# Expert output accumulation: where the output bias enters the PSUM sums, the accumulation flags, and the waits of the final add

A Trainium2 kernel in raw Bass, reviewed for correctness before it was run.

## The reference

~~~python
import numpy as np
import jax
import jax.numpy as jnp
def _softmax(x, axis=-1):
    return jax.nn.softmax(x, axis=axis)
def _gelu(x):
    return jax.nn.gelu(x, approximate=True)
def _silu(x):
    return jax.nn.silu(x)
def _sigmoid(x):
    return jax.nn.sigmoid(x)
def _layernorm(x, axis=-1, eps=1e-05):
    m = jnp.mean(x, axis=axis, keepdims=True)
    v = jnp.var(x, axis=axis, keepdims=True)
    return (x - m) / jnp.sqrt(v + eps)
def _scatter_add(tgt, idx, src, axis=0):
    return tgt.at[idx].add(src)
def _segment_sum(src, seg, n):
    return jax.ops.segment_sum(src, seg, n)
kernel_name = 'mk_perceiver_d1_seqx_r2_9c17eb'
def setup_inputs(seed: int=0):
    np.random.seed(seed)
    _w = jnp.asarray
    def _rec_inputs():
        import jax
        import jax.numpy as jnp
        _rk = jax.random.key(seed)
        x = -0.0002928 + 1 * jax.random.normal(jax.random.fold_in(_rk, 1), (4, 128, 512), jnp.float32)
        _lenS = 128 - jax.random.randint(jax.random.fold_in(_rk, 7), (4,), 0, max(1, 128 // 4) + 1, jnp.int32)
        _lenS2 = 2048 - jax.random.randint(jax.random.fold_in(_rk, 8), (4,), 0, max(1, 2048 // 4) + 1, jnp.int32)
        _ctx_1024P = jax.random.normal(jax.random.fold_in(_rk, 11), (4, 16, 512), jnp.float32)
        _ctx_1024c = jax.random.dirichlet(jax.random.fold_in(_rk, 511), 0.3 * jnp.ones((16,), jnp.float32), (4, 2048))
        _ctx_1024t = jnp.einsum('bsk,bkd->bsd', _ctx_1024c, _ctx_1024P)
        _ctx_1024t = _ctx_1024t * jax.lax.rsqrt(jnp.mean(jnp.square(_ctx_1024t)) + 1e-12) * 0.953939
        ctx_1024 = -1.39393e-06 + 0.999914 * (_ctx_1024t + 0.3 * jax.random.normal(jax.random.fold_in(_rk, 611), (4, 2048, 512), jnp.float32))
        fside_1x1xSxS2_0 = 0.000376506 + 0.999991 * jax.random.normal(jax.random.fold_in(_rk, 12), (1, 1, 128, 2048), jnp.float32)
        return (x, ctx_1024, fside_1x1xSxS2_0)
    x, ctx_1024, fside_1x1xSxS2_0 = _rec_inputs()
    def _L0_xattn_setup():
        import jax, jax.numpy as jnp
        import numpy as np
        NUM_HEADS = 16
        KEY_DEPTH = 512
        def _split_heads(x, h):
            b, l, d = x.shape
            return x.reshape(b, l, h, d // h).transpose(0, 2, 1, 3)
        key = jax.random.key(seed)
        ks = jax.random.split(key, 7)
        B, L, D = (2, 1024, 512)
        scale = 1.0 / np.sqrt(D)
        return {'query_antecedent': jax.random.normal(ks[0], (B, L, D), jnp.float32), 'memory_antecedent': jax.random.normal(ks[1], (B, L, D), jnp.float32), 'bias': jax.random.normal(ks[2], (1, 1, L, L), jnp.float32), 'Wq': jax.random.normal(ks[3], (D, KEY_DEPTH), jnp.float32) * scale, 'Wk': jax.random.normal(ks[4], (D, KEY_DEPTH), jnp.float32) * scale, 'Wv': jax.random.normal(ks[5], (D, KEY_DEPTH), jnp.float32) * scale, 'Wo': jax.random.normal(ks[6], (KEY_DEPTH, D), jnp.float32) * scale}
    _L0_xattn_all = _L0_xattn_setup()
    _L0_xattn_in = {k: v for k, v in _L0_xattn_all.items() if k in ('Wq', 'Wk', 'Wv', 'Wo')}
    del _L0_xattn_all
    def _L0_attn_setup():
        import jax, jax.numpy as jnp
        import numpy as np
        EPS = 1e-06
        def rmsnorm(x, w, eps=EPS):
            return x * jax.lax.rsqrt(jnp.mean(x * x, axis=-1, keepdims=True) + eps) * w
        def bitlinear(x, w, eps=EPS):
            xn = x * jax.lax.rsqrt(jnp.mean(x * x, axis=-1, keepdims=True) + eps)
            s = 127.0 / jnp.clip(jnp.max(jnp.abs(xn), axis=-1, keepdims=True), 1e-05, None)
            xq = xn + jax.lax.stop_gradient(jnp.clip(jnp.round(xn * s), -128.0, 127.0) / s - xn)
            ws = 1.0 / jnp.clip(jnp.mean(jnp.abs(w)), 1e-05, None)
            wq = w + jax.lax.stop_gradient(jnp.clip(jnp.round(w * ws), -1.0, 1.0) / ws - w)
            return xq @ wq.T
        def swish(x):
            return x * jax.nn.sigmoid(x)
        def hgrn_scan(i, f):
            B, L, D = i.shape
            def step(h, xf):
                i_t, f_t = xf
                h = f_t * h + i_t
                return (h, h)
            _, o = jax.lax.scan(step, jnp.zeros((B, D), i.dtype), (i.swapaxes(0, 1), f.swapaxes(0, 1)))
            return o.swapaxes(0, 1)
        B, L, H = (4, 2048, 512)
        I = 1408
        key = jax.random.key(seed)
        ks = jax.random.split(key, 12)
        w = lambda k, o, i_: jax.random.normal(k, (o, i_), jnp.float32) * 0.02
        return {'hidden_states': jax.random.normal(ks[0], (B, L, H), jnp.float32), 'lower_bound': jax.random.uniform(ks[1], (H,), jnp.float32), 'attn_norm_w': jnp.ones((H,), jnp.float32), 'w_i': w(ks[2], H, H), 'w_f': w(ks[3], H, H), 'w_g': w(ks[4], H, H), 'g_norm_w': jnp.ones((H,), jnp.float32), 'w_o': w(ks[5], H, H), 'mlp_norm_w': jnp.ones((H,), jnp.float32), 'w_gate': w(ks[6], 2 * I, H), 'w_down': w(ks[7], H, I)}
    _L0_attn_all = _L0_attn_setup()
    _L0_attn_in = {k: v for k, v in _L0_attn_all.items() if k in ('lower_bound', 'attn_norm_w', 'w_i', 'w_f', 'w_g', 'g_norm_w', 'w_o', 'mlp_norm_w', 'w_gate', 'w_down')}
    del _L0_attn_all
    def _L0_ffn_setup():
        import jax, jax.numpy as jnp
        import numpy as np
        TOP_K = 2
        def _moe(x, Wr, br, W1, b1, W2, b2):
            B, S, D = x.shape
            E = Wr.shape[1]
            xt = x.reshape(-1, D)
            logits = xt @ Wr + br
            top_vals, top_idx = jax.lax.top_k(logits, TOP_K)
            mask = jnp.zeros_like(logits, dtype=bool).at[jnp.arange(xt.shape[0])[:, None], top_idx].set(True)
            sparse_logits = jnp.where(mask, logits, -jnp.inf)
            gate = jax.nn.softmax(sparse_logits, axis=-1)
            h = jax.nn.relu(jnp.einsum('td,edh->teh', xt, W1) + b1)
            y = jnp.einsum('teh,ehd->ted', h, W2) + b2
            out = jnp.einsum('ted,te->td', y, gate)
            return out.reshape(B, S, D)
        key = jax.random.key(seed)
        ks = jax.random.split(key, 5)
        B, S, D, E, H = (2, 1024, 512, 8, 2048)
        scale = 1.0 / np.sqrt(D)
        return {'x': jax.random.normal(ks[0], (B, S, D), dtype=jnp.float32), 'Wr': jax.random.normal(ks[1], (D, E), dtype=jnp.float32) * scale, 'br': jnp.zeros((E,), dtype=jnp.float32), 'W1': jax.random.normal(ks[2], (E, D, H), dtype=jnp.float32) * scale, 'b1': jnp.zeros((E, H), dtype=jnp.float32), 'W2': jax.random.normal(ks[3], (E, H, D), dtype=jnp.float32) * (1.0 / np.sqrt(H)), 'b2': jnp.zeros((E, D), dtype=jnp.float32)}
    _L0_ffn_all = _L0_ffn_setup()
    _L0_ffn_in = {k: v for k, v in _L0_ffn_all.items() if k in ('Wr', 'br', 'W1', 'b1', 'W2', 'b2')}
    del _L0_ffn_all
    return {'x': x, 'ctx_1024': ctx_1024, 'fside_1x1xSxS2_0': fside_1x1xSxS2_0, 'L0_xattn_Wq': _L0_xattn_in['Wq'], 'L0_xattn_Wk': _L0_xattn_in['Wk'], 'L0_xattn_Wv': _L0_xattn_in['Wv'], 'L0_xattn_Wo': _L0_xattn_in['Wo'], 'L0_attn_lower_bound': _L0_attn_in['lower_bound'], 'L0_attn_attn_norm_w': _L0_attn_in['attn_norm_w'], 'L0_attn_w_i': _L0_attn_in['w_i'], 'L0_attn_w_f': _L0_attn_in['w_f'], 'L0_attn_w_g': _L0_attn_in['w_g'], 'L0_attn_g_norm_w': _L0_attn_in['g_norm_w'], 'L0_attn_w_o': _L0_attn_in['w_o'], 'L0_attn_mlp_norm_w': _L0_attn_in['mlp_norm_w'], 'L0_attn_w_gate': _L0_attn_in['w_gate'], 'L0_attn_w_down': _L0_attn_in['w_down'], 'L0_ffn_Wr': _L0_ffn_in['Wr'], 'L0_ffn_br': _L0_ffn_in['br'], 'L0_ffn_W1': _L0_ffn_in['W1'], 'L0_ffn_b1': _L0_ffn_in['b1'], 'L0_ffn_W2': _L0_ffn_in['W2'], 'L0_ffn_b2': _L0_ffn_in['b2']}
def reference(x, ctx_1024, fside_1x1xSxS2_0, L0_xattn_Wq, L0_xattn_Wk, L0_xattn_Wv, L0_xattn_Wo, L0_attn_lower_bound, L0_attn_attn_norm_w, L0_attn_w_i, L0_attn_w_f, L0_attn_w_g, L0_attn_g_norm_w, L0_attn_w_o, L0_attn_mlp_norm_w, L0_attn_w_gate, L0_attn_w_down, L0_ffn_Wr, L0_ffn_br, L0_ffn_W1, L0_ffn_b1, L0_ffn_W2, L0_ffn_b2):
    import jax
    import jax.numpy as jnp
    def _L0_xattn_ref(query_antecedent, memory_antecedent, bias, Wq, Wk, Wv, Wo):
        import jax, jax.numpy as jnp
        import numpy as np
        NUM_HEADS = 16
        KEY_DEPTH = 512
        def _split_heads(x, h):
            b, l, d = x.shape
            return x.reshape(b, l, h, d // h).transpose(0, 2, 1, 3)
        h = NUM_HEADS
        d_head = KEY_DEPTH // h
        q = _split_heads(query_antecedent @ Wq, h) * d_head ** (-0.5)
        k = _split_heads(memory_antecedent @ Wk, h)
        v = _split_heads(memory_antecedent @ Wv, h)
        logits = jnp.einsum('bhqd,bhkd->bhqk', q, k) + bias
        weights = jax.nn.softmax(logits, axis=-1)
        x = jnp.einsum('bhqk,bhkd->bhqd', weights, v)
        b, _, l, d = x.shape
        x = x.transpose(0, 2, 1, 3).reshape(b, l, h * d)
        return x @ Wo
    def _L0_attn_ref(hidden_states, lower_bound, attn_norm_w, w_i, w_f, w_g, g_norm_w, w_o, mlp_norm_w, w_gate, w_down):
        import jax, jax.numpy as jnp
        import numpy as np
        EPS = 1e-06
        def rmsnorm(x, w, eps=EPS):
            return x * jax.lax.rsqrt(jnp.mean(x * x, axis=-1, keepdims=True) + eps) * w
        def bitlinear(x, w, eps=EPS):
            xn = x * jax.lax.rsqrt(jnp.mean(x * x, axis=-1, keepdims=True) + eps)
            s = 127.0 / jnp.clip(jnp.max(jnp.abs(xn), axis=-1, keepdims=True), 1e-05, None)
            xq = xn + jax.lax.stop_gradient(jnp.clip(jnp.round(xn * s), -128.0, 127.0) / s - xn)
            ws = 1.0 / jnp.clip(jnp.mean(jnp.abs(w)), 1e-05, None)
            wq = w + jax.lax.stop_gradient(jnp.clip(jnp.round(w * ws), -1.0, 1.0) / ws - w)
            return xq @ wq.T
        def swish(x):
            return x * jax.nn.sigmoid(x)
        def hgrn_scan(i, f):
            B, L, D = i.shape
            def step(h, xf):
                i_t, f_t = xf
                h = f_t * h + i_t
                return (h, h)
            _, o = jax.lax.scan(step, jnp.zeros((B, D), i.dtype), (i.swapaxes(0, 1), f.swapaxes(0, 1)))
            return o.swapaxes(0, 1)
        B, L, H = (4, 2048, 512)
        I = 1408
        residual = hidden_states
        x = rmsnorm(hidden_states, attn_norm_w)
        i = bitlinear(x, w_i)
        f = jax.nn.sigmoid(bitlinear(x, w_f))
        f = lower_bound + (1.0 - lower_bound) * f
        i = swish(i) * (1.0 - f)
        o = hgrn_scan(i, f)
        g = bitlinear(x, w_g)
        o = rmsnorm(o, g_norm_w) * swish(g)
        o = bitlinear(o, w_o)
        residual = o + residual
        h = rmsnorm(residual, mlp_norm_w)
        y = bitlinear(h, w_gate)
        gate, y = jnp.split(y, 2, axis=-1)
        z = bitlinear(swish(gate) * y, w_down)
        return residual + z
    def _L0_ffn_ref(x, Wr, br, W1, b1, W2, b2):
        import jax, jax.numpy as jnp
        import numpy as np
        TOP_K = 2
        def _moe(x, Wr, br, W1, b1, W2, b2):
            B, S, D = x.shape
            E = Wr.shape[1]
            xt = x.reshape(-1, D)
            logits = xt @ Wr + br
            top_vals, top_idx = jax.lax.top_k(logits, TOP_K)
            mask = jnp.zeros_like(logits, dtype=bool).at[jnp.arange(xt.shape[0])[:, None], top_idx].set(True)
            sparse_logits = jnp.where(mask, logits, -jnp.inf)
            gate = jax.nn.softmax(sparse_logits, axis=-1)
            h = jax.nn.relu(jnp.einsum('td,edh->teh', xt, W1) + b1)
            y = jnp.einsum('teh,ehd->ted', h, W2) + b2
            out = jnp.einsum('ted,te->td', y, gate)
            return out.reshape(B, S, D)
        return _moe(x, Wr, br, W1, b1, W2, b2)
    x = x + _L0_xattn_ref(_layernorm(x, axis=-1), ctx_1024, fside_1x1xSxS2_0, L0_xattn_Wq, L0_xattn_Wk, L0_xattn_Wv, L0_xattn_Wo)
    x = x + _L0_attn_ref(_layernorm(x, axis=-1), L0_attn_lower_bound, L0_attn_attn_norm_w, L0_attn_w_i, L0_attn_w_f, L0_attn_w_g, L0_attn_g_norm_w, L0_attn_w_o, L0_attn_mlp_norm_w, L0_attn_w_gate, L0_attn_w_down)
    x = x + _L0_ffn_ref(_layernorm(x, axis=-1), L0_ffn_Wr, L0_ffn_br, L0_ffn_W1, L0_ffn_b1, L0_ffn_W2, L0_ffn_b2)
    return x
_drawn_inputs = setup_inputs
def setup_inputs(seed=0):
    import zlib
    import numpy as np
    out = dict(_drawn_inputs(seed))
    spreads = {'L0_attn_attn_norm_w': (1.0, 0.2),
     'L0_attn_g_norm_w': (1.0, 0.2),
     'L0_attn_mlp_norm_w': (1.0, 0.2),
     'L0_ffn_br': (0.0, 0.1),
     'L0_ffn_b1': (0.0, 0.35),
     'L0_ffn_b2': (0.0, 0.1)}
    factors = {}
    for name, (base, spread) in spreads.items():
        noise = np.random.default_rng([zlib.crc32(name.encode()), seed]).standard_normal(out[name].shape)
        drawn = base * np.exp(spread * noise) if base else spread * noise
        out[name] = jnp.asarray(drawn.astype(out[name].dtype))
    for name, factor in factors.items():
        out[name] = (out[name] * factor).astype(out[name].dtype)
    return out
~~~

## The kernel before

This version passed the check below.

Parts that the change does not touch are left out, as marked.

~~~python
from contextlib import ExitStack
import concourse.bass as bass
from concourse import mybir
F32 = mybir.dt.float32
F32R = mybir.dt.float32r
BF16 = mybir.dt.bfloat16
I32 = mybir.dt.int32
U32 = mybir.dt.uint32
ALU = mybir.AluOpType
ACT = mybir.ActivationFunctionType
AX = mybir.AxisListType
P = 128
B = 4
D = 512
DT = D // P
KEYS = 2048
HEADS = 16
DH = D // HEADS
QUAD = P // DH
CHUNK = 512
KTILES = KEYS // P
INNER = 1408
IT = INNER // P
CHUNKS = KEYS // CHUNK
BANK = 512
EXPERTS = 8
HID = 2048
HT = HID // P
STACKS = 3
PARTS = 3
SLOTS = 192
FEWER = (P, (P + SLOTS) // 2)
ROUNDS = -(-B * P // SLOTS)
ROUND_MAGIC = 1.5 * 2.0 ** 23
LOWEST = -3.0e38
MATS = ("i", "f", "g", "o", "gate", "down")
COLS = {"i": DT * D, "f": DT * D, "g": DT * D, "o": DT * D, "gate": DT * 2 * INNER, "down": IT * D}
FIRST = {mat: sum(COLS[m] for m in MATS[:i]) for i, mat in enumerate(MATS)}
TERN_COLS = sum(COLS.values())
GROUPS = ((0, 1), (2, 3))
# ... lines 41 to 44 left out
EITHER = "either"
def narrowed(step, columns):
    method, args, named, signal, by = step
    if method is None:
        return step
    return (method, tuple(arg[:, 0:columns] if arg.shape[-1] == SLOTS else arg for arg in args), named, signal, by)
class Queue:
# ... lines 52 to 57 left out
    def wait(self, *marks):
        for mark in marks:
            if mark is None:
                continue
            if isinstance(mark, list):
                self.wait(*mark)
                continue
            signal, count = mark
            if self.waited.get(id(signal), 0) < count:
                self.waited[id(signal)] = count
                self.steps.append((None, (signal, count), None, None, 0))
    def quiet(self, method, *args, **named):
        self.steps.append((method, args, named, None, 0))
    def begin_either(self):
# ... lines 72 to 80 left out
    def dma(self, signal, method, *args, **named):
        self.steps.append((method, args, named, signal, 16))
        signal.count += 16
        return (signal, signal.count)
    def last(self):
        return (self.done, self.done.count) if self.done.count else None
    def emit_either(self, engine, steps, tokens, widths):
        if not widths:
            self.emit(engine, steps)
            return
        with engine.If_cmp(tokens, widths[0], "IS_LE"):
            self.emit(engine, [narrowed(step, widths[0]) for step in steps])
        with engine.If_cmp(tokens, widths[0], "IS_GT"):
            self.emit_either(engine, steps, tokens, widths[1:])
    def emit(self, engine, steps):
        for method, args, named, signal, by in steps:
            if method is None:
                engine.wait_ge(args[0].sem, args[1])
                continue
            if method is EITHER:
                self.emit_either(engine, args, self.counts[named], FEWER)
                continue
            made = method(*args, **named)
            if signal is not None:
                made.then_inc(signal.sem, by)
    def replay(self, engine, load, counts):
        with ExitStack() as registers:
            self.counts = []
            if self.count_step is None:
                self.emit(engine, self.steps[:self.branch])
            else:
                self.emit(engine, self.steps[:self.count_step])
                for e in range(EXPERTS):
                    self.counts.append(registers.enter_context(engine.register(f"tokens{e}")))
                    engine.reg_load(self.counts[e], counts[0:1, e:e + 1])
                self.emit(engine, self.steps[self.count_step:self.branch])
        with engine.register("fullest") as fullest:
            engine.reg_load(fullest, load)
            with engine.If_cmp(fullest, SLOTS, "IS_GT"):
                self.emit(engine, self.steps[self.branch:self.join])
        self.emit(engine, self.steps[self.join:])
def perceiver_block(nc, a, out, debug=None):
    with ExitStack() as life:
        def sb(name, shape, dt, stack=life):
            return stack.enter_context(nc.sbuf_tensor(name, shape, dt))
        def signal(name):
            return Signal(life.enter_context(nc.semaphore(name)))
        pe, dve, act, pool, sp = nc.tensor, nc.vector, nc.scalar, nc.gpsimd, nc.sync
        T = Queue(signal("tensor_done"))
        V = Queue(signal("vector_done"))
        A = Queue(signal("scalar_done"))
        G = Queue(signal("gpsimd_done"))
        S = Queue(signal("sync_done"))
        psum = life.enter_context(nc.psum_tensor("psum", [P, 8, BANK], F32))
        ident = sb("ident", [P, P], F32)
        identb = sb("identb", [P, P], BF16)
        region_bias = ExitStack()
        biasmap = sb("biasmap", [P, KEYS], F32, region_bias)
        region_bias.close()
        x1 = sb("x1", [P, B, D], F32)
        stats = sb("stats", [P, B, 6], F32)
        meanvar = sb("meanvar", [P, B, 2], F32)
        minus_half = sb("minus_half", [P, B], F32)
        ones = sb("ones", [P, P], F32)
        magic = sb("magic", [P, 2], F32)
        wsum = sb("wsum", [P, 4], F32)
        wmean = sb("wmean", [P, 2, len(MATS)], F32)
        col = sb("col", [P, 48, B], F32)
        names = {}
        def scalars(name):
            names.setdefault(name, len(names))
            assert len(names) <= 48
            return col[:, names[name], :]
        def cols(column, group):
            return column[:, group[0]:group[-1] + 1]
# ... lines 156 to 170 left out
        def layernorm(dst, src, key, after):
            rstd = scalars(key)
            ready = []
            for group in GROUPS:
                for b in group:
                    V.wait(after[b], V.last())
                    m = V.op(dve.bn_stats, stats[:, b, :], src[:, b, :])
                    V.wait(m)
# ... lines 179 to 186 left out
        def transpose_tile(dst, src, bank, after, bank_free, copier):
# ... lines 188 to 191 left out
            copier.wait(m)
            if copier is A:
                return A.op(act.copy, dst, copied)
            return V.op(dve.tensor_copy, dst, copied)
# ... lines 196 to 199 left out
        WSLOTS = 4
# ... lines 201 to 214 left out
        PS = 2 * QUAD
# ... lines 216 to 221 left out
        PTS = 3
# ... lines 223 to 230 left out
        q_parts = nc.dram_tensor("q_parts", (2, D, B * P), F32, kind="Internal").ap()
        ternary_dram = nc.dram_tensor("ternary_weights", (P, TERN_COLS), BF16, kind="Internal").ap()
        attended = nc.dram_tensor("attended", (D, B * P), F32, kind="Internal").ap()
# ... lines 234 to 252 left out
        WORK = (4, 5, 6)
        OUT_BANK = 7
# ... lines 255 to 265 left out
        def project_keys(c, half, ready, tiles=range(DT)):
            for m in tiles:
                w = next_bank()
                T.wait(work_free[w], ready, wk_split)
                for k in range(DT):
                    wh, wl = wk_hi[:, k, m * P:(m + 1) * P], wk_lo[:, k, m * P:(m + 1) * P]
                    T.quiet(pe.matmul, psum[:, w, :], wh, ctx_part[:, half, 0, k, :], start=(k == 0), stop=False)
                    T.quiet(pe.matmul, psum[:, w, :], wh, ctx_part[:, half, 1, k, :], start=False, stop=False)
                    done = T.op(pe.matmul, psum[:, w, :], wl, ctx_part[:, half, 0, k, :], start=False, stop=(k == DT - 1))
                A.wait(done, kT_read[m])
                kT_ready[m, c] = work_free[w] = A.op(act.copy, kT[:, m, c * CHUNK:(c + 1) * CHUNK], psum[:, w, :])
                step()
        def project_values(c, half, tiles=range(CHUNK // P)):
            for t in tiles:
                w, kt = next_bank(), c * (CHUNK // P) + t
                T.wait(work_free[w], wv_split)
                for k in range(DT):
                    ch, cl = ctx_part[:, half, 0, k, t * P:(t + 1) * P], ctx_part[:, half, 1, k, t * P:(t + 1) * P]
                    T.quiet(pe.matmul, psum[:, w, :], ch, wv_hi[:, k, :], start=(k == 0), stop=False)
                    T.quiet(pe.matmul, psum[:, w, :], ch, wv_lo[:, k, :], start=False, stop=False)
                    done = T.op(pe.matmul, psum[:, w, :], cl, wv_hi[:, k, :], start=False, stop=(k == DT - 1))
                if c < CHUNKS - 1:
                    V.wait(done, v_read[kt])
# ... lines 289 to 304 left out
        def load_queries(n, b, g):
            S.wait(q_stored, queries_read[n % 2])
            for block, part in enumerate((0, 0, 1)):
                queries_loaded[n % 2] = S.dma(
                    s_queries[n % 2], sp.dma_start,
                    qstack[block * DH:(block + 1) * DH, n % 2, :, :].bitcast(F32),
                    q_parts[part, g * P:(g + 1) * P, b * P:(b + 1) * P].rearrange("(j d) t -> d j t", d=DH))
        def split_keys(g, free):
            V.wait(free, keys_moved, [kT_ready[g, c] for c in range(CHUNKS)])
# ... lines 314 to 323 left out
        def load_stack(n, g, j, split_done, free=None):
# ... lines 325 to 327 left out
            S.wait(slot_free[(QUAD * (n + 1) + j) % PS] if g == 0 else [stack_read[i], free])
            for block, part, ready in ((0, keys_hi, high), (2, keys_hi, high), (1, keys_lo, low)):
                S.wait(ready)
                stack_loaded[i] = S.dma(s_stack[i], sp.dma_start,
                                        place[block * DH:(block + 1) * DH, :].bitcast(F32),
                                        part[j * DH:(j + 1) * DH, :].bitcast(F32))
            keys_moved.append(stack_loaded[i])
        def scores(n, g, j):
# ... lines 336 to 340 left out
            for half in range(2):
                T.wait(s_free[half])
                for c in range(2 * half, 2 * half + 2):
                    done[half] = T.op(pe.matmul, psum[:, c, :], qstack[0:PARTS * DH, n % 2, j, :],
                                      place[0:PARTS * DH, c * CHUNK:(c + 1) * CHUNK], start=True, stop=True)
            stack_read[i] = queries_read[n % 2] = done[1]
            if g == 0:
# ... lines 348 to 370 left out
        def weighted_values(n, b, g, heads, quarter=None, meanwhile=None, exponentiate=None):
            half = n % 2
            outp = psum[:, OUT_BANK, half * P:(half + 1) * P]
            def turn_tile(kt):
# ... lines 375 to 383 left out
                q.wait(done, probT_read[r])
                if q is A:
                    work_free[w] = A.op(act.copy, probT[:, r, :], psum[:, w, :])
                else:
# ... lines 388 to 416 left out
            def finish(direct=None):
                multiply(KTILES - 2)
                product = multiply(KTILES - 1)
                V.wait(rT_ready[0], product, attended_stored[half])
                dst = oT[:, half, :] if direct is None else direct
                m = rT_read[0] = out_read[half] = V.op(dve.tensor_tensor, dst, outp, rT[:, :], ALU.mult)
                if direct is not None:
                    return
                S.wait(m)
                attended_stored[half] = S.dma(s_attended[half], sp.dma_start,
                                              attended[g * P:(g + 1) * P, b * P:(b + 1) * P], oT[:, half, :])
            for kt in range(KTILES) if quarter is None else range(STARTS[quarter], STARTS[quarter + 1]):
                if kt == KTILES - 2 and exponentiate:
                    result = exponentiate(negated)
                turn_tile(kt)
                if kt in STARTS and meanwhile:
                    negated = meanwhile()
                if kt >= 2:
# ... lines 435 to 450 left out
        STARTS = (0, 4, 8, 12, KTILES)
        AT_ONCE = (3,)
# ... lines 453 to 458 left out
        def ternary_steps(mats, size):
# ... lines 460 to 464 left out
            def load():
                S.wait(slot_free)
                for mat in mats:
                    source = rows(a[weights_raw[mat]])
                    at = (first[mat] + 1) * size
                    mark["raw"] = S.dma(s_raw, sp.dma_start,
                                        prob_flat[:, at:at + COLS[mat]].rearrange("p (k n) -> p k n",
                                                                                  n=source.shape[2]), source)
            def add_up(mat, part, parts):
                width = COLS[mat] // parts
                at = (first[mat] + 1) * size + part * width
                V.wait(mark["raw"])
                column = mats.index(mat) * parts + part
                mark["sum"] = V.op(dve.tensor_reduce, wsum[:, column:column + 1], prob_flat[:, at:at + width], AX.X,
                                   ALU.add, apply_absolute_value=True)
            def mean(parts):
                w, count, those = next_bank(), len(mats), slice(MATS.index(mats[0]), MATS.index(mats[-1]) + 1)
                T.wait(mark["sum"], work_free[w])
                m = T.op(pe.matmul, psum[:, w, 0:count * parts], ones[:, :], wsum[:, 0:count * parts], start=True,
                         stop=True)
                V.wait(m)
                m = work_free[w] = V.op(dve.tensor_reduce, wmean[:, 0, those],
# ... lines 487 to 501 left out
            def finish_piece(p):
                A.wait(mark[p], A.last())
                mark["made"] = A.op(act.activation, result(p), raw(p), ACT.Identity, bias=magic[:, 1:2], scale=1.0)
            def store():
# ... lines 506 to 508 left out
                ternary_stored = S.dma(
                    s_ternary, sp.dma_start,
                    ternary_dram[:, FIRST[mats[0]]:FIRST[mats[0]] + n * size].rearrange("p (n s) -> p n s", n=n),
                    prob_flat[:, 0:n * size].rearrange("p (n s) -> p n s", n=n).bitcast(BF16)[:, :, 0:size])
                slot_free = [[ternary_stored, V.last(), A.last()]] * PS
            nothing = lambda: None
            parts = COLS[mats[0]] // (2 * INNER) or 1
            steps = [load] + [nothing] * 5
            steps += [lambda mat=mat, part=part: add_up(mat, part, parts) for mat in mats for part in range(parts)]
            steps += [nothing, lambda: mean(parts)]
            for p in range(len(pieces) + 1):
# ... lines 520 to 527 left out
        WINDOWS = {1: (("i", "f", "g", "o"), DT * D), 2: (("gate",), INNER), 3: (("down",), INNER)}
# ... lines 529 to 633 left out
        s_ternary_in = signal("ternary_in")
        S.wait(ctx_read[0], ctx_read[1], stack_read, T.last(), ternary_stored)
        tern_loaded = S.dma(s_ternary_in, sp.dma_start, ternary[:, :], ternary_dram)
        x1_ready = []
# ... lines 638 to 652 left out
        add_attention(B - 1)
        attention_over = [q.last() for q in (T, V, A, G)]
        region_2 = ExitStack()
        sb("place_of_ternary", [P, TERN_COLS], BF16, region_2)
# ... lines 657 to 686 left out
        def squares(key, src, width, marks):
            ready = []
            for group in GROUPS:
                for b in group:
                    A.wait(marks[b], A.last())
                    m = A.op(act.activation, junk[:, 0:width], src(b), ACT.Square,
                             accum_out=scalars(key)[:, b:b + 1])
# ... lines 694 to 696 left out
        def quantize(key, src, dst, width, marks, known=None):
# ... lines 698 to 708 left out
            for b in range(0 if known else B):
                V.wait(marks[b])
                peaks.append(V.op(dve.tensor_reduce, peak[:, b:b + 1], src(b), AX.X, ALU.max,
                                  apply_absolute_value=True))
            rounded, steps = [], []
            for group in GROUPS:
                part = lambda column: cols(column, group)
                V.wait([peaks[b] for b in group], rn[group[0]])
                m = V.op(dve.tensor_tensor, part(peak), part(peak), part(scalars(key + "_rn")), ALU.mult)
                V.wait(m)
                m = V.op(dve.tensor_scalar, part(quantum), part(peak), 1e-5, 1.0 / 127.0, ALU.max, ALU.mult)
                steps.append(m)
                V.wait(m)
                m = V.op(dve.reciprocal, part(factor), part(quantum))
                V.wait(m)
                m = V.op(dve.tensor_tensor, part(factor), part(factor), part(scalars(key + "_rn")), ALU.mult)
                A.wait(m)
                rounded += [A.op(act.activation, src(b), src(b), ACT.Identity, bias=magic[:, 0:1],
# ... lines 727 to 732 left out
        def turn_integers(dst, src, tiles, marks):
            done = []
            for b in range(B):
                copied = []
                for k0 in range(0, tiles, 4):
# ... lines 738 to 746 left out
                    args = (dst[:, k0:ks[-1] + 1, b * P:(b + 1) * P],
                            half[:, 0:len(ks) * P].rearrange("p (k t) -> p k t", t=P))
                    m = bank_free[w] = (V.op(dve.tensor_copy, *args) if q is V else A.op(act.copy, *args))
                    copied.append(m)
                done.append(copied)
# ... lines 752 to 780 left out
        def recur(c, gated):
            V.wait(*gated)
            m = V.op(dve.scalar_tensor_tensor, scan[:, 0, c, :], scan[:, 1, c, :], 1.0, scan[:, 0, c, :],
                     ALU.subtract, ALU.mult, reverse0=True)
            V.wait(m)
            for b in range(B):
# ... lines 787 to 869 left out
        def z_sums(b):
            A.wait(z_ready[b], A.last())
            squared = A.op(act.activation, junk[:, 0:INNER], z[:, b, :], ACT.Square,
                           accum_out=scalars("qz_rn")[:, b:b + 1])
            V.wait(z_ready[b])
            z_known.append((squared, V.op(dve.tensor_reduce, scalars("qz_peak")[:, b:b + 1], z[:, b, :], AX.X,
                                          ALU.max, apply_absolute_value=True)))
        z_known = []
        for b in range(B):
# ... lines 879 to 918 left out
        x1_ready = x2_ready
        phase2_over = [q.last() for q in (T, V, A, G)]
        wslot += [sb(f"wslot{i}", [P, DT * HID], F32) for i in range(2, WSLOTS)]
        xm = sb("xm", [P, B, D], F32)
# ... lines 923 to 930 left out
        b1 = sb("b1", [P, EXPERTS, HT], F32)
        b2 = sb("b2", [EXPERTS, D], F32)
        iota_e = sb("iota_e", [P, EXPERTS], F32)
        iota_s = sb("iota_s", [P, SLOTS], F32)
# ... lines 935 to 942 left out
        gate = sb("gate", [P, B, EXPERTS], F32)
        gateT = sb("gateT", [EXPERTS, B * P], F32)
        chosen = sb("chosen", [P, B, EXPERTS], F32)
        chosenb = sb("chosenb", [P, B, EXPERTS], BF16)
# ... lines 947 to 950 left out
        picked = sb("picked", [P, 2, DT, SLOTS], F32)
        pickT = sb("pickT", [P, 2, B * P], F32R)
        slot_gate = sb("slot_gate", [P, 2, 2], F32)
        yT = sb("yT", [P, DT, SLOTS], F32)
        y_hi = sb("y_hi", [P, 2, D], F32R)
        y_lo = sb("y_lo", [P, 2, D], F32R)
        STILES = [(st, min(P, SLOTS - st * P)) for st in range(-(-SLOTS // P))]
# ... lines 958 to 973 left out
        S.dma(s_route, sp.dma_start, b1[:, :, :], a["b1_t"])
        route_loaded = S.dma(s_route, sp.dma_start, b2[:, :], a["b2"])
        loads[0, 1] = expert_loads(1)
        G.wait(phase2_over)
        A.wait(phase2_over)
        V.wait(phase2_over)
        G.op(pool.iota, iota_e[:, :], [[1, EXPERTS]], base=0, channel_multiplier=0,
             allow_small_or_imprecise_dtypes=True)
        G.op(pool.iota, iota_s[:, :], [[1, SLOTS]], base=1, channel_multiplier=0,
             allow_small_or_imprecise_dtypes=True)
        m = G.op(pool.memset, onesb[:, :], 1.0)
        G.wait(m)
        route_constants = G.op(pool.affine_select, out=before[:, :], in_=onesb[:, :], compare_op=ALU.is_gt, fill=0.0,
                               base=0, pattern=[[1, P]], channel_multiplier=-1)
        OUT = range(4)
        RING = (4, 5, 6, 7)
# ... lines 990 to 997 left out
        for b in range(B + 1):
# ... lines 999 to 1003 left out
            if b:
                T.wait(xmT_ready[b - 1], route_loaded, bank_free[logit_bank])
                for k in range(DT):
                    m = T.op(pe.matmul, psum[:, logit_bank, (b - 1) * EXPERTS:b * EXPERTS],
# ... lines 1008 to 1046 left out
        V.wait(m)
        for b in range(B):
            m = V.op(dve.scalar_tensor_tensor, gate[:, b, :], onehot[:, b, 1, :], gates2[:, b, 3:4], gate[:, b, :],
                     ALU.mult, ALU.add)
        gate_ready = m
        w = ring()
        T.wait(chosen_ready, bank_free[w])
        for b in range(B):
            for earlier in range(b):
                T.quiet(pe.matmul, psum[:, w, b * EXPERTS:(b + 1) * EXPERTS], onesb[:, :], chosenb[:, earlier, :],
                        start=(earlier == 0), stop=False)
            T.quiet(pe.matmul, psum[:, w, b * EXPERTS:(b + 1) * EXPERTS], before[:, :], chosenb[:, b, :],
                    start=(b == 0), stop=True)
        for b in range(B):
            m = T.op(pe.matmul, psum[:, w, B * EXPERTS:(B + 1) * EXPERTS], onesb[:, :], chosenb[:, b, :],
                     start=(b == 0), stop=(b == B - 1))
        V.wait(m)
        m = V.op(dve.scalar_tensor_tensor, place[:, :, :].rearrange("p b e -> p (b e)"), psum[:, w, 0:B * EXPERTS],
                 1.0, chosen[:, :, :].rearrange("p b e -> p (b e)"), ALU.add, ALU.mult)
        place_ready = m
        V.op(dve.tensor_copy, counts[:, :], psum[:, w, B * EXPERTS:(B + 1) * EXPERTS])
        load_ready = bank_free[w] = V.op(dve.tensor_reduce, load[:, :], psum[:, w, B * EXPERTS:(B + 1) * EXPERTS],
                                         AX.X, ALU.max)
        w = ring()
        T.wait(gate_ready, bank_free[w])
        for b in range(B):
            m = T.op(pe.transpose, psum[0:EXPERTS, w, b * P:(b + 1) * P], gate[:, b, :], ident[:, :])
        A.wait(m)
        gateT_ready = bank_free[w] = A.op(act.copy, gateT[:, :], psum[0:EXPERTS, w, :])
        class Last:
            pick = [None, None]
            picked = [None, None]
            pickT = slot_gate = hidden = yT = y = None
        def gather(pair, r, half):
            for b in range(B):
                for i in range(2):
                    V.wait(place_ready, Last.pick[half])
                    e = 2 * pair + i
                    picks = V.op(dve.tensor_scalar, pick[:, half, b, i, :], iota_s[:, :], float(r * SLOTS),
                                 place[:, b, e:e + 1], ALU.add, ALU.is_equal)
            for k in range(DT):
                w = ring()
                T.wait(picks, xm_ready, bank_free[w])
                for b in range(B):
                    for part in (xm_hi, xm_lo):
                        m = T.op(pe.matmul, psum[:, w, 0:2 * SLOTS], part[:, b, k * P:(k + 1) * P],
                                 pick[:, half, b, :, :].rearrange("p i s -> p (i s)"),
                                 start=(b == 0 and part is xm_hi), stop=(b == B - 1 and part is xm_lo))
                A.wait(m, Last.picked)
                m = bank_free[w] = A.op(act.copy, picked[:, :, k, :],
                                        psum[:, w, 0:2 * SLOTS].rearrange("p (i s) -> p i s", i=2))
            return m
        def hidden_layer(e, i, slot_mark, gathered, r, turn_output):
            slot, loaded = slot_mark
            if r == 0:
                T.begin_either()
            w1 = wslot[slot][:, :].rearrange("p (k n) -> p k n", k=DT)
            marks = []
            for h in range(HT):
                if h == HT - 3:
                    if r == 0:
                        T.end_either(e)
                    gated = turn_output()
                    if r == 0:
                        T.begin_either()
                w = ring()
                T.wait(loaded, gathered, bank_free[w])
# ... lines 1114 to 1116 left out
                if h % 2:
                    A.wait(m, Last.hidden)
                    m2 = A.op(act.activation, hidden[:, h, :], psum[:, w, 0:SLOTS], ACT.Relu, bias=b1[:, e, h:h + 1])
                else:
                    V.wait(m, Last.hidden)
                    m2 = V.op(dve.tensor_scalar, hidden[:, h, :], psum[:, w, 0:SLOTS], b1[:, e, h:h + 1], 0.0,
                              ALU.add, ALU.max)
                bank_free[w] = m2
                marks.append(m2)
            w_free[slot] = Last.picked[i] = m
            if r == 0:
                T.end_either(e)
            return marks, gated
        def output_layer(slot_mark, hidden_ready, e, r):
            slot, loaded = slot_mark
            if r == 0:
                T.begin_either()
            w2 = wslot[slot][:, :].rearrange("p (h n) -> p h n", h=HT)
            for k in range(DT):
                w = ring()
                T.wait(loaded, bank_free[w])
                for h in range(HT):
                    T.wait(hidden_ready[h])
                    m = T.op(pe.matmul, psum[:, w, 0:SLOTS], w2[:, h, k * P:(k + 1) * P], hidden[:, h, :],
                             start=(h == 0), stop=(h == HT - 1))
                q = A if k % 2 else V
                q.wait(m, Last.yT)
                out_mark = bank_free[w] = (A.op(act.copy, yT[:, k, :], psum[:, w, 0:SLOTS]) if q is A else
                                           V.op(dve.tensor_copy, yT[:, k, :], psum[:, w, 0:SLOTS]))
            w_free[slot] = Last.hidden = m
            if r == 0:
                T.end_either(e)
            return [V.last(), A.last()]
        first_scatter = [True]
        def slot_tables(e, i, half):
            for st, rows_ in STILES:
                w = ring()
                T.wait(bank_free[w])
                for b in range(B):
                    m = T.op(pe.transpose, psum[0:rows_, w, b * P:(b + 1) * P],
                             pick[:, half, b, i, st * P:st * P + rows_].bitcast(F32), ident[:, :])
                V.wait(m, Last.pickT)
                bank_free[w] = V.op(dve.tensor_copy, pickT[0:rows_, st, :], psum[0:rows_, w, :])
            w = ring()
            T.wait(gate_ready, bank_free[w])
            for st, rows_ in STILES:
                for b in range(B):
                    m = T.op(pe.matmul, psum[0:rows_, w, st:st + 1],
                             pick[:, half, b, i, st * P:st * P + rows_].bitcast(F32), gate[:, b, e:e + 1],
                             start=(b == 0), stop=(b == B - 1))
            Last.pick[half] = m
            V.wait(m, Last.slot_gate)
            for st, rows_ in STILES:
                m = bank_free[w] = V.op(dve.tensor_copy, slot_gate[0:rows_, st, i:i + 1], psum[0:rows_, w, st:st + 1])
            return m
        def turn_output(i, yT_ready, tables):
            for st, rows_ in STILES:
                w = ring()
                T.wait(yT_ready, bank_free[w])
                for k in range(DT):
                    m = Last.yT = T.op(pe.transpose, psum[0:rows_, w, k * P:(k + 1) * P],
                                       yT[:, k, st * P:st * P + rows_], ident[:, :])
                A.wait(m, tables, Last.y)
                m = A.op(act.activation, y_hi[0:rows_, st, :], psum[0:rows_, w, :], ACT.Copy,
                         scale=slot_gate[0:rows_, st, i:i + 1])
                V.wait(m, Last.y)
                m = bank_free[w] = V.op(dve.scalar_tensor_tensor, y_lo[0:rows_, st, :], psum[0:rows_, w, :],
                                        slot_gate[0:rows_, st, i:i + 1], y_hi[0:rows_, st, :].bitcast(F32),
                                        ALU.mult, ALU.subtract)
            Last.slot_gate = m
            return m
        def scatter(gated):
            T.wait(gated)
            for b in OUT:
                T.wait(bank_free[b])
                for st, rows_ in STILES:
                    for part in (y_hi, y_lo):
                        m = T.op(pe.matmul, psum[:, b, :], pickT[0:rows_, st, b * P:(b + 1) * P],
                                 part[0:rows_, st, :], start=(first_scatter[0] and st == 0 and part is y_hi),
                                 stop=False, skip_group_check=True)
            first_scatter[0] = False
            Last.y = Last.pickT = m
        def experts_round(r, preloaded):
            waiting = None
            for pair in range(EXPERTS // 2):
                half = pair % 2
                gathered = gather(pair, r, half)
                for i in range(2):
                    e = 2 * pair + i
                    w1_mark, w2_mark = preloaded.pop((r, e)) if (r, e) in preloaded else expert_loads(e)
                    hidden_ready, gated = hidden_layer(e, i, w1_mark, gathered, r,
                                                       lambda: turn_output(*waiting) if waiting else None)
                    if waiting:
                        scatter(gated)
                    tables = slot_tables(e, i, half)
                    yT_ready = output_layer(w2_mark, hidden_ready, e, r)
                    if e + 2 < EXPERTS:
                        preloaded[r, e + 2] = expert_loads(e + 2)
                    waiting = (i, yT_ready, tables)
            scatter(turn_output(*waiting))
        T.wait(load_ready)
        T.count_step = len(T.steps)
        experts_round(0, loads)
        everyone = (T, V, A, G, S)
        state = [q.last() for q in (T, V, A, G)]
        known = {q: dict(q.waited) for q in everyone}
        for q, name in zip(everyone, ("tensor", "vector", "scalar", "gpsimd", "sync")):
            q.wait(load_ready)
            q.branch = len(q.steps)
            known[q] = dict(q.waited)
            q.done = signal(name + "_extra_done")
        s_w = [signal(f"extra_weights{i}_in") for i in range(WSLOTS)]
        saved_bank_free = dict(bank_free)
        for r in range(1, ROUNDS):
            loads = {(r, 0): expert_loads(0), (r, 1): expert_loads(1)}
            experts_round(r, loads)
        for q, name in zip(everyone, ("tensor", "vector", "scalar", "gpsimd", "sync")):
            q.join = len(q.steps)
            q.waited = known[q]
            q.done = signal(name + "_end_done")
        T.wait(gateT_ready, route_loaded)
        out_ready = []
        for b in OUT:
            m = T.op(pe.matmul, psum[:, b, :], gateT[:, b * P:(b + 1) * P], b2[:, :], start=False, stop=True,
                     skip_group_check=True)
            V.wait(m)
            out_ready.append(V.op(dve.tensor_tensor, x1[:, b, :], psum[:, b, :], x1[:, b, :], ALU.add))
        s_out = signal("out_stored")
        for b in range(B):
            S.wait(out_ready[b])
            stored = S.dma(s_out, sp.dma_start, out[b], x1[:, b, :])
        S.wait(stored)
        block = life.enter_context(nc.Block())
        @block.tensor
        def _(engine):
            T.replay(engine, load[0:1, 0:1], counts)
        @block.vector
        def _(engine):
            V.replay(engine, load[0:1, 0:1], counts)
        @block.scalar
        def _(engine):
            A.replay(engine, load[0:1, 0:1], counts)
        @block.gpsimd
        def _(engine):
            G.replay(engine, load[0:1, 0:1], counts)
        @block.sync
        def _(engine):
            S.replay(engine, load[0:1, 0:1], counts)
def lay_out(i):
    import numpy as np
    c = lambda t: np.ascontiguousarray(np.asarray(t))
    return {
        "x": c(i["x"]), "ctx_t": c(np.asarray(i["ctx_1024"]).transpose(0, 2, 1)),
        "bias": c(np.asarray(i["fside_1x1xSxS2_0"]).reshape(P, KEYS)),
        "wq": c(i["L0_xattn_Wq"]), "wk": c(i["L0_xattn_Wk"]), "wv": c(i["L0_xattn_Wv"]), "wo": c(i["L0_xattn_Wo"]),
        "attn_norm": c(i["L0_attn_attn_norm_w"]), "g_norm": c(i["L0_attn_g_norm_w"]),
        "mlp_norm": c(i["L0_attn_mlp_norm_w"]), "lower": c(np.asarray(i["L0_attn_lower_bound"]).reshape(DT, P).T),
        "wr": c(i["L0_ffn_Wr"]), "br": c(i["L0_ffn_br"]), "w1": c(i["L0_ffn_W1"]), "w2": c(i["L0_ffn_W2"]),
        "b1_t": c(np.asarray(i["L0_ffn_b1"]).reshape(EXPERTS, HT, P).transpose(2, 0, 1)), "b2": c(i["L0_ffn_b2"]),
        "w_i_t": c(np.asarray(i["L0_attn_w_i"]).T), "w_f_t": c(np.asarray(i["L0_attn_w_f"]).T),
        "w_g_t": c(np.asarray(i["L0_attn_w_g"]).T), "w_o_t": c(np.asarray(i["L0_attn_w_o"]).T),
        "w_gate_t": c(np.asarray(i["L0_attn_w_gate"]).T), "w_down_t": c(np.asarray(i["L0_attn_w_down"]).T),
    }
def kernel(**inputs):
    import concourse.bacc as bacc
    from concourse.bass_utils import run_bass_kernel_spmd
    nc = bacc.Bacc("TRN2", target_bir_lowering=False, num_devices=1, dynamic_dma_scratch_size=1024)
    arrays = {f"in_{name}": t for name, t in lay_out(inputs).items()}
    args = {name[3:]: nc.dram_tensor(name, t.shape, mybir.dt.from_np(t.dtype), kind="ExternalInput").ap()
            for name, t in arrays.items()}
    out = nc.dram_tensor("out_x", (B, P, D), F32, kind="ExternalOutput").ap()
    perceiver_block(nc, args, out)
    return run_bass_kernel_spmd(nc, [arrays], core_ids=[0]).results[0]["out_x"]
~~~

## The change

The gated output bias `gateT.T @ b2` now opens each of the four output banks before the experts run, with `start=True`. Every scatter matmul then simply accumulates onto it, so the `first_scatter` flag is no longer needed. The tensor engine has no work left after the conditional extra rounds: the vector engine waits on the last scatter into each bank and adds that bank to `x1`. The unused `debug`, `state` and `saved_bank_free` go away.

~~~diff
--- before.py
+++ after.py
@@ -118,9 +118,9 @@
             engine.reg_load(fullest, load)
             with engine.If_cmp(fullest, SLOTS, "IS_GT"):
                 self.emit(engine, self.steps[self.branch:self.join])
         self.emit(engine, self.steps[self.join:])
-def perceiver_block(nc, a, out, debug=None):
+def perceiver_block(nc, a, out):
     with ExitStack() as life:
         def sb(name, shape, dt, stack=life):
             return stack.enter_context(nc.sbuf_tensor(name, shape, dt))
         def signal(name):
@@ -1076,8 +1076,9 @@
         class Last:
             pick = [None, None]
             picked = [None, None]
             pickT = slot_gate = hidden = yT = y = None
+            sums = [None] * B
         def gather(pair, r, half):
             for b in range(B):
                 for i in range(2):
                     V.wait(place_ready, Last.pick[half])
@@ -1146,9 +1147,8 @@
             w_free[slot] = Last.hidden = m
             if r == 0:
                 T.end_either(e)
             return [V.last(), A.last()]
-        first_scatter = [True]
         def slot_tables(e, i, half):
             for st, rows_ in STILES:
                 w = ring()
                 T.wait(bank_free[w])
@@ -1187,15 +1187,12 @@
             return m
         def scatter(gated):
             T.wait(gated)
             for b in OUT:
-                T.wait(bank_free[b])
                 for st, rows_ in STILES:
                     for part in (y_hi, y_lo):
-                        m = T.op(pe.matmul, psum[:, b, :], pickT[0:rows_, st, b * P:(b + 1) * P],
-                                 part[0:rows_, st, :], start=(first_scatter[0] and st == 0 and part is y_hi),
-                                 stop=False, skip_group_check=True)
-            first_scatter[0] = False
+                        m = Last.sums[b] = T.op(pe.matmul, psum[:, b, :], pickT[0:rows_, st, b * P:(b + 1) * P],
+                                                part[0:rows_, st, :], start=False, stop=True, skip_group_check=True)
             Last.y = Last.pickT = m
         def experts_round(r, preloaded):
             waiting = None
             for pair in range(EXPERTS // 2):
@@ -1215,32 +1212,34 @@
                     waiting = (i, yT_ready, tables)
             scatter(turn_output(*waiting))
         T.wait(load_ready)
         T.count_step = len(T.steps)
+        T.wait(gateT_ready, route_loaded)
+        for b in OUT:
+            T.wait(bank_free[b])
+            T.quiet(pe.matmul, psum[:, b, :], gateT[:, b * P:(b + 1) * P], b2[:, :], start=True, stop=False,
+                    skip_group_check=True)
         experts_round(0, loads)
         everyone = (T, V, A, G, S)
-        state = [q.last() for q in (T, V, A, G)]
+        main_sums = list(Last.sums)
         known = {q: dict(q.waited) for q in everyone}
         for q, name in zip(everyone, ("tensor", "vector", "scalar", "gpsimd", "sync")):
             q.wait(load_ready)
             q.branch = len(q.steps)
             known[q] = dict(q.waited)
             q.done = signal(name + "_extra_done")
         s_w = [signal(f"extra_weights{i}_in") for i in range(WSLOTS)]
-        saved_bank_free = dict(bank_free)
         for r in range(1, ROUNDS):
             loads = {(r, 0): expert_loads(0), (r, 1): expert_loads(1)}
             experts_round(r, loads)
+        V.wait(Last.sums)
         for q, name in zip(everyone, ("tensor", "vector", "scalar", "gpsimd", "sync")):
             q.join = len(q.steps)
             q.waited = known[q]
             q.done = signal(name + "_end_done")
-        T.wait(gateT_ready, route_loaded)
         out_ready = []
         for b in OUT:
-            m = T.op(pe.matmul, psum[:, b, :], gateT[:, b * P:(b + 1) * P], b2[:, :], start=False, stop=True,
-                     skip_group_check=True)
-            V.wait(m)
+            V.wait(main_sums[b])
             out_ready.append(V.op(dve.tensor_tensor, x1[:, b, :], psum[:, b, :], x1[:, b, :], ALU.add))
         s_out = signal("out_stored")
         for b in range(B):
             S.wait(out_ready[b])
~~~

## The check

The check is the build for the chip, then a run in the instruction-level simulator with its race detector on. The run must end, and the outputs must be finite and agree with the reference within bounds. The ways it can end:

A. it passes
B. a data race: two accesses to the same memory (SBUF, PSUM or DRAM) that nothing orders, a PSUM bank conflict among them
C. a semaphore race: a wait that different increments can meet, or an increment or clear that is not ordered with a wait and can change what the wait sees
D. deadlock or hang: instructions wait on each other for ever, whether the build finds the cycle, the simulator stops, or the run times out
E. NaN or inf turns up in an output or on the way
F. wrong values: finite, but they differ from the reference by more than the check allows
G. a read of memory that was never written or still holds another tile's data, or an access out of bounds
H. the build refuses the kernel: no space, an operand or instruction that the hardware rules do not allow, or a check of the builder such as low-precision accumulation
I. the chip stops the program with an error

## The review, before the run

**Start of the output banks.** Banks 0–3 are now first written by the bias matmul with `start=True`, over all 128 partitions and 512 columns. The Trainium skill's PSUM page says such a matmul clears the written bits of its bank over the quadrants it writes, and that later matmuls without it add where the bits are set. One start per bank precedes every scatter in T's program order. `RING = (4, 5, 6, 7)` keeps all other expert traffic out of banks 0–3, so no second start can clear these bits.

**Earlier users of banks 0–3.** The bias runs earlier than the first scatter did, so old readers matter. T waits `bank_free[b]` per bank, after `T.wait(load_ready)` and `T.wait(gateT_ready, route_loaded)`. `load_ready` is a V mark issued after `V.wait(phase2_over)` and after the routing chain that consumed the logits. Any phase 2 or routing reader of these banks is therefore finished. Dropping `T.wait(bank_free[b])` from `scatter` loses nothing, because only `ring()` banks get new marks afterwards.

**Operands of the bias.** `gateT` is written once by `act.copy`, and its mark is `gateT_ready`. `b2` is the last DMA on `s_route` before `route_loaded`. Both live in the outer stack, and no visible code rewrites them. A's copy depends only on T transposes already issued, so the earlier wait cannot close a cycle.

**Count loading.** `T.count_step` is set after `T.wait(load_ready)` and before the new steps. `reg_load` still follows the wait, and the bias lands between `count_step` and `branch`, outside any either group. It is emitted exactly once and `narrowed` never sees it.

**Final read, extra rounds skipped.** `main_sums = list(Last.sums)` copies the marks before `T.done` is replaced, so they name `tensor_done`. V waits `main_sums[b]`, the last of four matmuls into bank b (two `STILES`, `y_hi` and `y_lo`) in the last scatter. V's recorded waits on `tensor_done` are lower, so the step is not elided. The quiet bias matmul is earlier on the same in-order engine. While V reads bank 0, T may write bank 1, which is a different bank.

**Final read, extra rounds taken.** `ROUNDS` is 3, since `-512 // 192` is -3. Rounds 1 and 2 replace every `Last.sums[b]` with marks on `tensor_extra_done`. `V.wait(Last.sums)` is recorded before `q.join`, so it sits inside the conditional steps; `wait` unpacks lists. All four banks are final before V leaves the branch. `q.waited = known[q]` then forgets these waits, so the skipped path never depends on a semaphore that was not raised.

**Engines after the join.** T has no join steps, and `emit` accepts an empty list. S still waits `out_ready[b]`, V's own end signal, before each store.

**Python details.** `Last.sums` is a list on the class, mutated in place; the copy protects the main marks. `B` is a module global. `state` and `saved_bank_free` have no later visible use. `debug` could in principle be named in an omitted line, though `kernel` never passed it.

**Numerics.** The bias is added first instead of last, in fp32; the difference is rounding. Stale columns from narrowed matmuls come from the same ring banks as before.

**Least trusted place.** `start=False, stop=True, skip_group_check=True` on every scatter sets the last-matmul flag repeatedly, and later scatters still add to the same bank. The PSUM page reports that the last-matmul flag has no observable effect on hardware, and the group check is skipped on both the bias and the scatters. Every read also follows a `stop=True`. A stricter group rule in the simulator is the main remaining risk, followed by the wait that now ends V's conditional block.

Chances: A 91%, B 2%, C 1%, D 1%, E 0.5%, F 2%, G 0.5%, H 1.5%, I 0.5%.

Forecast: A

## The result

The version passed the check.

## An earlier try

An earlier version of this change deadlocked:

~~~text
DeadlockException: Deadlock detected!
simulate(): machine quiescent with 9 timeline(s) still parked — deadlock:
  core 0 I-15148: parked on SemWait { wait: SyncWait { sync_type: semaphore, id: 134, ant_name: Some("tensor_extra_done"), wait_mode: sem_ge_imm, wait_value: Some(2932), wait_reg: None }, receive_overhead_ns: 7 }
  core 0 I-15150: parked on DeviceAcquire { device: Engine { engine: DVE, component: WAIT_STAGE }, role: OTHER, parts: DeviceParts { mask: 65535, mode: 0 } }
  core 0 I-15152: parked on DeviceAcquire { device: Engine { engine: DVE, component: WAIT_STAGE }, role: OTHER, parts: DeviceParts { mask: 65535, mode: 0 } }
  core 0 I-15154: parked on DeviceAcquire { device: Engine { engine: DVE, component: WAIT_STAGE }, role: OTHER, parts: DeviceParts { mask: 65535, mode: 0 } }
  core 0 I-17663: parked on SemWait { wait: SyncWait { sync_type: semaphore, id: 144, ant_name: Some("vector_end_done"), wait_mode: sem_ge_imm, wait_value: Some(1), wait_reg: None }, receive_overhead_ns: 0 }
  core 0 I-17673: parked on DeviceAcquire { device: Engine { engine: DVE, component: WAIT_STAGE }, role: OTHER, parts: DeviceParts { mask: 65535, mode: 0 } }
[cut]
~~~

From that version to this one:

~~~diff
--- before.py
+++ after.py
@@ -113,19 +113,19 @@
                 for e in range(EXPERTS):
                     self.counts.append(registers.enter_context(engine.register(f"tokens{e}")))
                     engine.reg_load(self.counts[e], counts[0:1, e:e + 1])
                 self.emit(engine, self.steps[self.count_step:self.branch])
         with engine.register("fullest") as fullest:
             engine.reg_load(fullest, load)
             with engine.If_cmp(fullest, SLOTS, "IS_GT"):
                 self.emit(engine, self.steps[self.branch:self.join])
         self.emit(engine, self.steps[self.join:])
-def perceiver_block(nc, a, out, debug=None):
+def perceiver_block(nc, a, out):
     with ExitStack() as life:
         def sb(name, shape, dt, stack=life):
             return stack.enter_context(nc.sbuf_tensor(name, shape, dt))
         def signal(name):
             return Signal(life.enter_context(nc.semaphore(name)))
         pe, dve, act, pool, sp = nc.tensor, nc.vector, nc.scalar, nc.gpsimd, nc.sync
         T = Queue(signal("tensor_done"))
         V = Queue(signal("vector_done"))
         A = Queue(signal("scalar_done"))
@@ -1214,37 +1214,37 @@
         T.wait(load_ready)
         T.count_step = len(T.steps)
         T.wait(gateT_ready, route_loaded)
         for b in OUT:
             T.wait(bank_free[b])
             T.quiet(pe.matmul, psum[:, b, :], gateT[:, b * P:(b + 1) * P], b2[:, :], start=True, stop=False,
                     skip_group_check=True)
         experts_round(0, loads)
         everyone = (T, V, A, G, S)
-        state = [q.last() for q in (T, V, A, G)]
+        main_sums = list(Last.sums)
         known = {q: dict(q.waited) for q in everyone}
         for q, name in zip(everyone, ("tensor", "vector", "scalar", "gpsimd", "sync")):
             q.wait(load_ready)
             q.branch = len(q.steps)
             known[q] = dict(q.waited)
             q.done = signal(name + "_extra_done")
         s_w = [signal(f"extra_weights{i}_in") for i in range(WSLOTS)]
-        saved_bank_free = dict(bank_free)
         for r in range(1, ROUNDS):
             loads = {(r, 0): expert_loads(0), (r, 1): expert_loads(1)}
             experts_round(r, loads)
+        V.wait(Last.sums)
         for q, name in zip(everyone, ("tensor", "vector", "scalar", "gpsimd", "sync")):
             q.join = len(q.steps)
             q.waited = known[q]
             q.done = signal(name + "_end_done")
         out_ready = []
         for b in OUT:
-            V.wait(Last.sums[b])
+            V.wait(main_sums[b])
             out_ready.append(V.op(dve.tensor_tensor, x1[:, b, :], psum[:, b, :], x1[:, b, :], ALU.add))
         s_out = signal("out_stored")
         for b in range(B):
             S.wait(out_ready[b])
             stored = S.dma(s_out, sp.dma_start, out[b], x1[:, b, :])
         S.wait(stored)
         block = life.enter_context(nc.Block())
         @block.tensor
         def _(engine):
~~~

## Which parts matter

Each of these was run through the same check:

- the change without its part at lines 1150 to 1197 (from `first_scatter = [True]`) of the kernel before: failed with a data race ("PsumBankConflict: PSUM bank conflict (core 0): PE WRITE(psum) and the earlier DVE READ(psum) both use PSUM bank 0, partitions 0-31, and nothing orders them: the earlier instruction is DVE instruction #972 and engine PE is only synchronized with DVE instructions through #971. Two engines may not access one 2048-byte PSUM bank within the same 32-partition quadrant at the same time, reads included and whether or not their bytes overlap (here partitions 0-127 on DVE and 0-127 on PE): the bank is one single-ported RAM per partition and the hardware does not a")
- the change without its part at lines 1233 to 1242 (from `for q, name in zip(everyone, ("tensor", "vector", "scalar", "gpsimd", `) of the kernel before: gave wrong values ("output 0 (4, 128, 512): relative error 3.351e-02 (under 2e-2 is asked for); farthest at (3, 125, 275): 3.434054374694824 for 2.3535702228546143")

## Why

**Which semaphore the final add waits on.** In code order the four adds come after the join. The scatters of the extra rounds come before it, in `self.steps[self.branch:self.join]`, and are emitted under `If_cmp(fullest, SLOTS, "IS_GT")`.

The earlier try waited after the join on `Last.sums[b]`. By then rounds 1 and 2 had replaced those marks with marks on `tensor_extra_done`. The vector engine parked there on value 2932, and another waiter parked on `vector_end_done` at 1, the mark of the first add.

The number 2932 can be counted from the code. One round counts 128 gather, 512 hidden, 512 output, 128 table, 64 transpose and 128 scatter matmuls, 1472 in all. This assumes that the loop left out of `hidden_layer` counts one matmul per `k`. Two rounds give 2944. Bank 0's last scatter is twelve matmuls before the end, which is 2932.

If the branch had been taken, the tensor engine would have raised that count. The deadlock therefore indicates that the check's data skips the extra rounds. Now `main_sums = list(Last.sums)` keeps round 0's marks on `tensor_done`, which are raised on either path. `V.wait(Last.sums)` sits before `q.join`, inside the conditional steps. Without `list(...)` the two names would share one list and the deadlock should return (not run).

**The wait is really emitted.** `Queue.wait` drops a wait that it believes already made. In round 1 `slot_tables` calls `V.wait(m, Last.pickT)`, and there `Last.pickT` is round 0's last scatter mark. That records a `tensor_done` count at least as high as every entry of `main_sums`. `q.waited = known[q]` restores the record taken at the branch, so the four waits after the join stay. Without that restoration they would be dropped, and the skipped path would read the banks unordered (not run).

**The scatter must record its marks.** The run that left out the scatter's part kept every entry of `Last.sums` at `None`, and `wait` passes over `None`. It failed with a PSUM conflict in bank 0: a DVE read was not ordered with a later PE write. PE was synchronized only through the DVE instruction just before that read. This fits the final add running ahead of the last scatter, because `T.wait(gated)` waits on the last `y_lo` operation and the add comes next on V.

That version also kept the first scatter's `start=True`, which would overwrite the new bias. The race stopped the run before any value could show this.

**The bias enters once.** The opening matmul uses `start=True`, all scatters use `start=False`, and `RING` keeps other expert traffic out of banks 0–3. The run that kept the old closing matmul beside the new opening one added `gateT.T @ b2` twice. Its relative error was 3.351e-02 where under 2e-2 is asked for. A second bias with a spread of 0.1 would be of that order if outputs are typically about the size of the one expected value printed.

**The banks are free when the bias arrives.** `T.wait(load_ready)` follows the vector engine's wait on `phase2_over`, and `T.wait(bank_free[b])` stands before each opening matmul. The version passed with the race detector on.

**Not settled.** The taken branch, with `V.wait(Last.sums)` in it, appears not to have been exercised by any run shown. The farthest point of the doubled-bias run is off by about 1.08, more than a gated `b2` alone would be expected to give. The output of the passing version at that point is not shown, so what else contributes there is unknown.

## On a chip

The pass does not cover an input that sends more than `SLOTS` tokens to one expert; that rests on the code and on the deadlock of the earlier try. A missing order on that path would matter on silicon, since the Trainium skill's PSUM page reports that two engines in one bank and quadrant at the same time raise an error and that colliding reads mostly return wrong data. The repeated `stop=True` rests on the same page, which reports no observable effect of the last-matmul flag on hardware.

## The review in hindsight

The forecast was right. The step that decided it was that `main_sums = list(Last.sums)` "copies the marks before `T.done` is replaced, so they name `tensor_done`". The earlier try took its final waits from `Last.sums` after the extra rounds and deadlocked there; besides that it lacked only `V.wait(Last.sums)` before the join and the removal of unused names.

One reason was misplaced. The review says of `q.waited = known[q]` that it "then forgets these waits, so the skipped path never depends on a semaphore that was not raised". Freedom from that semaphore comes from `main_sums` and from the place of `V.wait(Last.sums)` before the join. Restoring the record does a different job: it keeps the final waits from being dropped, since `V.wait(m, Last.pickT)` in round 1 already records round 0's last scatter. The claim that "V's recorded waits on `tensor_done` are lower" depends on that restoration.

The review placed its main remaining risk in the group flags. The runs with parts left out failed instead over marks that were missing and over a bias added twice.

## What to carry to other kernels

When a final wait moves from a closing instruction to the last producers, check which semaphore each mark names and whether a conditional block can skip its increments. Take the marks of the unconditional path before the block, and wait for the block's own marks inside it. If waits are dropped by a record of earlier waits, check that the record is restored at the join. When a term moves to the opening of an accumulation, confirm that one `start=True` opens that accumulation in each bank, ahead of every other term, and that the old term is gone.
